# A change to a kernel

A Trainium2 kernel in raw Bass. Each change is traced through the code before it is run; then its result is given, and at the end why.

## The inputs

From the reference program:

~~~python
kernel_name = 'mk_perceiver_d1_seqx_r4_97f606'
~~~

The reference program's inputs, by name, type and shape:

~~~text
x: float32 [1, 128, 256]
ctx_1024: float32 [1, 12544, 256]
L0_xattn_Wq: float32 [256, 256]
L0_xattn_bq: float32 [256]
L0_xattn_Wk: float32 [256, 256]
L0_xattn_bk: float32 [256]
L0_xattn_Wv: float32 [256, 256]
L0_xattn_bv: float32 [256]
L0_xattn_Wo: float32 [256, 256]
L0_xattn_bo: float32 [256]
L0_attn_in_proj_w: float32 [1024, 256]
L0_attn_in_proj_b: float32 [1024]
L0_attn_conv_w: float32 [512, 1, 4]
L0_attn_conv_b: float32 [512]
L0_attn_dt_w: float32 [512, 512]
L0_attn_dt_b: float32 [512]
L0_attn_b_w: float32 [512, 512]
L0_attn_c_w: float32 [512, 512]
L0_attn_A_log: float32 [512]
L0_attn_D_param: float32 [512]
L0_attn_out_w: float32 [256, 512]
L0_attn_out_b: float32 [256]
L0_ffn_W_exp: float32 [256, 1024]
L0_ffn_b_exp: float32 [1024]
L0_ffn_up_weights: float32 [10, 512, 2, 2]
L0_ffn_up_bias: float32 [1024]
L0_ffn_down_weights: float32 [10, 512, 2, 2]
L0_ffn_W_con: float32 [1024, 256]
L0_ffn_b_con: float32 [256]
L0_ffn_down_bias: float32 [256]
~~~

## The kernel

This version passes the check below. Parts that the changes do not touch are left out, as marked.

~~~python
from contextlib import ExitStack
import concourse.bass as bass
from concourse import mybir
F32 = mybir.dt.float32
F32R = mybir.dt.float32r
ALU = mybir.AluOpType
ACT = mybir.ActivationFunctionType
AX_X = mybir.AxisListType.X
P = 128
D = 256
DC = D // P
NQ = 128
# ... lines 13 to 16 left out
CT = 2
CK = TK * CT
NCH = NK // CK
GP = 4
VW = 32
STACK = 3
K_COPIES = 2 * GP
ONE_ROW = 32 * STACK
INNER = 512
IC = INNER // P
TAPS = 4
HID = 1024
HC = HID // P
STAGES = 10
LN_EPS = 1e-5
# ... lines 32 to 38 stand in the diff
        def sb(name, shape, dt=F32):
            return ctx.enter_context(nc.sbuf_tensor(name, shape, dt))
        def pb(name, shape, dt=F32):
            return ctx.enter_context(nc.psum_tensor(name, shape, dt))
        def sem(name):
            return ctx.enter_context(nc.semaphore(name))
        ident = sb("ident", [P, P])
        side = sb("side", [P, 2])
        x_tok = sb("x_tok", [P, D])
        xn_tok = sb("xn_tok", [P, D])
        xn_T = sb("xn_T", [P, DC, NQ])
        stats = sb("stats", [P, 6])
# ... lines 51 to 61 left out
        bk = sb("bk", [P, 2])
        bv2 = sb("bv2", [P, CT, D])
        bo = sb("bo", [P, D])
        q_T = sb("q_T", [P, 2, NQ])
        q_hi = sb("q_hi", [P, 2, 2, NQ], F32R)
        q_lo = sb("q_lo", [P, 2, 2, NQ], F32R)
        q_stack = sb("q_stack", [P, 2, GP, 2, NQ], F32R)
# ... lines 69 to 71 left out
        k_hi = [sb(f"k_hi{i}", [P, 2, CK], F32R) for i in range(2)]
        k_stack = [sb(f"k_stack{i}", [P, 2, GP, CK], F32R) for i in range(2)]
        v_sb = [sb(f"v_sb{i}", [P, CT, H, VW]) for i in range(2)]
        probs = [sb(f"probs{i}", [P, 8, NQ]) for i in range(4)]
        mx = sb("mx", [P, H])
        neg_max = sb("neg_max", [H, NQ], F32R)
        acc_sb = sb("acc_sb", [P, 4, NQ])
        r_sum = sb("r_sum", [P, H])
        attn = sb("attn", [P, D])
        attn_T = sb("attn_T", [P, DC, NQ])
# ... lines 82 to 87 left out
        in_w = sb("in_w", [P, DC, 2 * INNER])
        in_b = sb("in_b", [P, 2 * IC])
        conv_w = sb("conv_w", [P, IC, TAPS])
        conv_b = sb("conv_b", [P, IC])
        dt_w = sb("dt_w", [P, IC, INNER])
        b_w = sb("b_w", [P, IC, INNER])
        c_w = sb("c_w", [P, IC, INNER])
        dt_b = sb("dt_b", [P, IC])
        a_log = sb("a_log", [P, IC])
        neg_a = sb("neg_a", [P, IC])
        d_par = sb("d_par", [P, IC])
        out_w = sb("out_w", [P, IC, D])
        out_b = sb("out_b", [P, D])
        xb = sb("xb", [P, IC, TAPS - 1 + NQ])
        u = sb("u", [P, IC, NQ])
        (z_tanh, gate, conv, c_tanh, d_u, dt_x, dt_a, dt_e) = (
            probs[i // 2][:, i % 2 * IC:(i % 2 + 1) * IC, :] for i in range(8))
        (b_t, c_t, decay, states, y_mix) = (
            sb(n, [P, IC, NQ]) for n in ("b_t", "c_t", "decay", "states", "y_mix"))
        half_in_b = sb("half_in_b", [P, IC])
        half_conv_w = sb("half_conv_w", [P, IC, TAPS])
        half_conv_b = sb("half_conv_b", [P, IC])
# ... lines 110 to 125 left out
        acc = pb("acc", [P, 4, NQ])
        scores = [pb(f"scores{i}", [P, 2 * 512]) for i in range(2)]
        k_ps = [pb(f"k_ps{i}", [P, 2, CK]) for i in range(2)]
        v_ps = pb("v_ps", [P, CT, D])
# ... lines 130 to 134 left out
        wk_split, wv_split = sem("wk_split"), sem("wv_split")
        split_hi, split = sem("split_hi"), sem("split")
        k_done, v_done = sem("k_done"), sem("v_done")
        k_hi_done, k_lo_done = sem("k_hi_done"), sem("k_lo_done")
# ... lines 139 to 147 left out
        acc_copied, acc_turned, attn_ready, attn_turned, attn_T_ready, wo_done, x1_ready = (sem(n) for n in (
            "acc_copied", "acc_turned", "attn_ready", "attn_turned", "attn_T_ready", "wo_done", "x1_ready"))
        in_done_x, in_done_z, halved, conv_ready, conv_tanhed, z_tanhed, u_ready = (sem(n) for n in (
            "in_done_x", "in_done_z", "halved", "conv_ready", "conv_tanhed", "z_tanhed", "u_ready"))
        dt_done, b_done, c_done, dt_abs, dt_log, dt_arg, decay_ready, b_ready, c_ready, neg_a_ready = (
            sem(n) for n in ("dt_done", "b_done", "c_done", "dt_abs", "dt_log", "dt_arg", "decay_ready",
# ... lines 154 to 159 left out
        (g_raw, g_hi, g_split, g_k, g_k_hi, g_k_copied, g_k_lo, g_scored, g_read, g_v, g_v_ready, g_exped,
         g_weighed, g_turned, g_shift, g_shift_in, g_zeroed, g_acc_copied, g_acc_turned, g_attn,
         g_attn_turned, g_attn_T, g_wo_done, g_maxed) = (sem("g_" + n) for n in (
             "raw", "hi", "split", "k", "k_hi", "k_copied", "k_lo", "scored", "read", "v", "v_ready", "exped",
             "weighed", "turned", "shift", "shift_in", "zeroed", "acc_copied", "acc_turned", "attn",
             "attn_turned", "attn_T", "wo_done", "maxed"))
        g_step = sem("g_step")
        butterfly = sem("butterfly")
        rows_in = sem("rows_in")
        b_half, b_turned, b_whole, b_placed = sem("b_half"), sem("b_turned"), sem("b_whole"), sem("b_placed")
        butterflies_done = sem("butterflies_done")
        e_turned, e_copied = sem("e_turned"), sem("e_copied")
        dve_step, act_step = sem("dve_step"), sem("act_step")
        def row_on_all(name):
# ... lines 174 to 181 stand in the diff
            def later(self, n):
                return Chunk(self.c + n, (self.par + n) % 2, self.nth + (n + self.par) // 2,
                             None if self.number is None else self.number + n)
            def has(self, n):
                return self.number is None or self.number + n <= LAST
        def peeled(c):
            return Chunk(c, c % 2, c // 2 + 1, c)
        def over_chunks(eng, step):
            step(peeled(0))
            with eng.Fori(0, (NCH - 5) // 2) as n:
                step(Chunk(2 * n + 1, 1, n + 1))
                step(Chunk(2 * n + 2, 0, n + 2))
            for c in range(NCH - 4, NCH):
                step(peeled(c))
# ... lines 196 to 206 left out
        def _(sp):
# ... lines 208 to 212 left out
            def copy_k_hi(par, copied):
                for r in range(2):
                    for j in range(GP):
                        sp.dma_start(k_stack[par][32 * r:32 * r + 32, :, j, :].bitcast(F32),
                                     k_hi[par][32 * j:32 * j + 32, :, :].bitcast(F32)).then_inc(copied, 16)
# ... lines 218 to 227 left out
            load_context(peeled(0))
            sp.dma_start(bk[:, :], A["bk"]).then_inc(wk_in, 16)
# ... lines 230 to 232 left out
            load_context(peeled(1))
# ... lines 234 to 236 left out
            load_context(peeled(2))
            stack_k(peeled(0))
            sp.wait_ge(q_ready, 4)
            for j in range(GP):
# ... lines 241 to 245 left out
            load_context(peeled(3))
            stack_k(peeled(1))
            sp.dma_start(wo[:, :, :], A["wo"]).then_inc(wo_in, 16)
            sp.dma_start(bo[:, :], row_on_all("bo")).then_inc(wo_in, 16)
            def load_late():
                for to, name in ((in_w, "in_w"), (conv_w, "conv_w")):
                    sp.dma_start(to[:, :, :], A[name]).then_inc(mixer_in, 16)
                for to, name in ((in_b, "in_b"), (conv_b, "conv_b"), (dt_b, "dt_b"), (a_log, "a_log"),
                                 (d_par, "d_par")):
                    sp.dma_start(to[:, :], A[name]).then_inc(mixer_in, 16)
                for to, name in ((dt_w, "dt_w"), (b_w, "b_w"), (c_w, "c_w"), (out_w, "out_w")):
                    sp.dma_start(to[:, :, :], A[name]).then_inc(mixer_w_in, 16)
# ... lines 258 to 261 left out
            def step(k):
                if k.has(4):
                    load_context(k.later(4))
                if k.has(2):
                    stack_k(k.later(2))
                if k.number == LAST - 2:
                    load_late()
            over_chunks(sp, step)
# ... lines 270 to 291 left out
        def _(pe):
            def times_wk(par):
                terms = ((wk_hi, c_hi), (wk_lo, c_hi), (wk_hi, c_lo))
                for g in range(2):
                    n = 0
                    for w, c in terms:
                        for kc in range(DC):
                            last = pe.matmul(k_ps[par][:, g, :], w[:, kc, g * P:(g + 1) * P],
                                             c[par][:, kc, :], start=(n == 0), stop=(n == 5))
                            n += 1
                return last
            def project_k(k):
                pe.wait_ge(split, k.c + 1)
                wait_from(pe, k_lo_done, k.c - 1, k, 2)
                times_wk(k.par).then_inc(k_done, 1)
            def times_wv(par):
                terms = ((c_hi, wv_hi), (c_hi, wv_lo), (c_lo, wv_hi))
                for t in range(CT):
                    n = 0
                    for c, w in terms:
                        for kc in range(DC):
                            last = pe.matmul(v_ps[:, t, :], c[par][:, kc, t * TK:(t + 1) * TK],
                                             w[:, kc, :], start=(n == 0), stop=(n == 5))
                            n += 1
                return last
            def project_v(k):
                pe.wait_ge(split, k.c + 1)
                wait_from(pe, v_ready, k.c, k, 1)
                times_wv(k.par).then_inc(v_done, 1)
            def times_q(par, i):
                t, g = i // 2, i % 2
                for j in range(GP):
                    last = pe.matmul(scores[i % 2][:, j * 2 * NQ:(j + 1) * 2 * NQ],
                                     k_stack[par][:, g, j, t * TK:(t + 1) * TK],
                                     q_stack[:, g, j, :, :], start=True, stop=True)
                return last
            def score(k, i):
                if i == 0:
                    pe.wait_ge(stacked[k.par], 16 * K_COPIES * k.nth)
                    pe.wait_ge(k_lo_done, k.c + 1)
# ... lines 332 to 341 left out
            def scores_by_query(b):
                for i in range(4):
                    g, j, s = b // 2, 2 * (b % 2) + i // 2, i % 2
                    last = pe.matmul(scores[b % 2][:, i * CK:(i + 1) * CK], q_stack[0:ONE_ROW, g, j, s, :],
                                     k_stack[0][0:ONE_ROW, g, j, :], start=True, stop=True)
                return last
            def out_attention(copied, turned, ready, a_turned, a_ready, done, between=lambda: None):
                pe.wait_ge(copied, 1)
                for b in range(4):
                    last = pe.transpose(scores[0][:, b * P:(b + 1) * P], acc_sb[:, b, :], ident[:, :])
                last.then_inc(turned, 1)
                pe.wait_ge(ready, 1)
                for kc in range(DC):
                    last = pe.transpose(scores[1][:, kc * NQ:(kc + 1) * NQ], attn[:, kc * P:(kc + 1) * P],
                                        ident[:, :])
                last.then_inc(a_turned, 1)
                between()
                pe.wait_ge(a_ready, 1)
                pe.wait_ge(wo_in, 32)
                for kc in range(DC):
                    last = pe.matmul(v_ps[:, 0, :], attn_T[:, kc, :], wo[:, kc, :],
                                     start=(kc == 0), stop=(kc == DC - 1))
                last.then_inc(done, 1)
            pe.wait_ge(consts_in, 32)
            def keep_warm(n):
                for _ in range(n):
                    pe.matmul(acc[:, :, :].rearrange("p a q -> p (a q)"), wk_hi[:, 0, 0:P],
                              k_stack[0][:, 0, 0:2, :].rearrange("p j n -> p (j n)"), start=True, stop=True)
            def turn_normed(nth, to):
                pe.wait_ge(xn_ready, nth)
                for kc in range(DC):
                    last = pe.transpose(to[:, kc * NQ:(kc + 1) * NQ], xn_tok[:, kc * P:(kc + 1) * P],
# ... lines 374 to 376 left out
            turn_normed(1, scores[0])
            pe.wait_ge(wk_split, 1)
            project_k(peeled(0))
            pe.wait_ge(wq_in, 32)
            for g in range(2):
                for kc in range(DC):
                    last = pe.matmul(scores[1][:, g * NQ:(g + 1) * NQ], wq[:, kc, g * P:(g + 1) * P],
                                     xn_T[:, kc, :], start=(kc == 0), stop=(kc == DC - 1))
            last.then_inc(q_done, 1)
            pe.wait_ge(k_hi_done, 1)
            pe.wait_ge(q_ready, 2)
            for j in range(GP):
                pair = slice(32 * j, 32 * j + 32)
                for g in range(2):
                    for s in range(2):
                        at = 512 * (j % 2) + (2 * g + s) * TK
# ... lines 393 to 403 stand in the diff
            pe.wait_ge(pool_const, 1)
            def step(k):
                for t in range(CT):
                    for i in (2 * t, 2 * t + 1):
                        if k.number != 0 or t > 0:
                            pe.wait_ge(exped, 4 * k.c + i - 1)
                        score(k, i)
                    if t == 0 and k.number != 0:
                        for i in (2, 3):
                            weigh(k.later(1), i)
                    if t == 1:
# ... lines 415 to 417 left out
                    if t == 0 and k.has(2):
                        project_k(k.later(2))
                    if t == 1 and k.has(1):
                        project_v(k.later(1))
            over_chunks(pe, step)
            for i in (2, 3):
                pe.wait_ge(exped, 4 * LAST + i + 1)
                weigh(peeled(LAST), i)
            def turn_ok():
                pe.wait_ge(ok_ready, 1)
                pe.transpose(scores[1][0:1, 512:512 + P], ok_row[:, :], ident[:, :]).then_inc(ok_turned, 1)
            out_attention(acc_copied, acc_turned, attn_ready, attn_turned, attn_T_ready, wo_done, turn_ok)
            def general():
# ... lines 431 to 442 left out
                pe.wait_ge(g_zeroed, 1)
                with pe.Fori(0, NCH) as n:
                    pe.wait_ge(g_split, n + (NCH + 1))
                    times_wk(0).then_inc(g_k, 1)
                    times_wv(0).then_inc(g_v, 1)
                    pe.wait_ge(g_k_copied, 16 * K_COPIES * n + 16 * K_COPIES * (NCH + 1))
                    pe.wait_ge(g_k_lo, n + (NCH + 1))
                    pe.wait_ge(g_v_ready, n + 1)
                    for i in range(4):
                        times_q(0, i).then_inc(g_scored, 1)
                        pe.wait_ge(g_exped, 4 * n + (i + 1))
# ... lines 454 to 489 stand in the diff
                last = pe.matmul(k_ps[0][:, 0, :], y_mix[:, kc, :], out_w[:, kc, :],
                                 start=(kc == 0), stop=(kc == IC - 1))
            last.then_inc(out_proj_done, 1)
            keep_warm(WARM[3])
            turn_normed(3, scores[1])
            for m in range(HC):
                for kc in range(DC):
                    last = pe.matmul(scores[0][:, m * NQ:(m + 1) * NQ], up_y[kc][:, m * P:(m + 1) * P],
                                     xn_T[:, kc, :], start=(kc == 0), stop=(kc == DC - 1))
                if m % 4 == 3:
                    last.then_inc(h_done, 1)
            pe.wait_ge(e_copied, 4)
            keep_warm(WARM[4])
            for m in range(HC):
                pe.wait_ge(gelu_ready, m // 4 + 1)
                last = pe.matmul(k_ps[1][:, 0, :], gelu[:, m, :], e_con[m // 4][:, m % 4, :],
# ... lines 506 to 508 left out
        def _(act):
            def round_k(par):
                for g in range(2):
                    last = act.activation(k_hi[par][:, g, :], k_ps[par][:, g, :], ACT.Identity,
                                          bias=bk[:, g:g + 1])
                return last
            def k_high(k):
                act.wait_ge(k_done, k.c + 1)
                wait_from(act, stacked[k.par], 16 * K_COPIES * (k.nth - 1), k, 2)
                round_k(k.par).then_inc(k_hi_done, 1)
            def exp_scores(i):
                return act.activation(probs[i][:, :, :].rearrange("p h q -> p (h q)"), scores[i % 2][:, :],
                                      ACT.Exp, scale=DH ** -0.5)
            def negate_maxima():
                return act.activation(neg_max[:, :], acc[0:H, 0, :], ACT.Copy, scale=-1.0)
            def root(nth):
# ... lines 525 to 530 stand in the diff
            act.wait_ge(pool_const, 1)
            for r in (0, 2):
                for j in range(GP):
                    act.activation(q_stack[32 * r:32 * r + 32, :, j, :, :], q_hi[32 * j:32 * j + 32, :, :, :],
                                   ACT.Copy).then_inc(q_hi_stacked, 1)
            act.wait_ge(max_turned, 1)
            negate_maxima().then_inc(shift_ready, 1)
            k_high(peeled(1))
            def step(k):
                for i in range(4):
                    act.wait_ge(scored, 4 * k.c + i + 1)
                    if k.number != 0:
                        act.wait_ge(weighed, 4 * k.c + i - 3)
                    exp_scores(i).then_inc(exped, 1)
                    if i == 1 and k.has(2):
                        k_high(k.later(2))
# ... lines 547 to 552 stand in the diff
                    round_k(0).then_inc(g_k_hi, 1)
                act.wait_ge(g_turned, 1)
                negate_maxima().then_inc(g_shift, 1)
                with act.Fori(0, NCH) as n:
                    act.wait_ge(g_k, n + (NCH + 1))
                    round_k(0).then_inc(g_k_hi, 1)
                    for i in range(4):
                        act.wait_ge(g_scored, 4 * n + (4 * NCH + i + 1))
# ... lines 561 to 571 stand in the diff
            act.activation(half_conv_w[:, :, :], conv_w[:, :, :], ACT.Copy, scale=0.5).then_inc(halved, 1)
            act.activation(half_conv_b[:, :], conv_b[:, :], ACT.Copy, scale=0.5).then_inc(halved, 1)
            act.activation(neg_a[:, :], a_log[:, :], ACT.Exp).then_inc(act_step, 1)
            act.wait_ge(act_step, 1)
            act.activation(neg_a[:, :], neg_a[:, :], ACT.Copy, scale=-1.0).then_inc(neg_a_ready, 1)
            for half in range(2):
                act.wait_ge(conv_ready, half + 1)
                act.activation(c_tanh[:, 2 * half:2 * half + 2, :], conv[:, 2 * half:2 * half + 2, :],
                               ACT.Tanh).then_inc(conv_tanhed, 1)
# ... lines 581 to 596 stand in the diff
            act.wait_ge(c_done, 1)
            act.activation(c_t[:, :, :].rearrange("p e n -> p (e n)"),
                           v_ps[:, :, :].rearrange("p t n -> p (t n)"), ACT.Tanh).then_inc(c_ready, 1)
            root(3)
            for half in range(2):
                act.wait_ge(h_ready, half + 1)
                act.activation(gelu[:, 4 * half:4 * half + 4, :], h_pre[:, 4 * half:4 * half + 4, :],
                               ACT.Gelu).then_inc(gelu_ready, 1)
        @block.vector
        def _(dve):
            steps = {dve_step: 0, g_step: 0}
            def chain(ins, step=dve_step):
                steps[step] += 1
                ins.then_inc(step, 1)
                dve.wait_ge(step, steps[step])
            def split_weights(hi, lo, w):
                chain(dve.tensor_copy(hi[:, :, :], w[:, :, :]))
                return dve.tensor_tensor(lo[:, :, :], w[:, :, :], hi[:, :, :], ALU.subtract)
            def high_context(par):
                return dve.tensor_copy(c_hi[par][:, :, :], raw[par][:, :, :])
            def low_context(par):
                return dve.tensor_tensor(c_lo[par][:, :, :], raw[par][:, :, :], c_hi[par][:, :, :],
                                         ALU.subtract)
            def split_context(k):
                dve.wait_ge(raw_in[k.par], 16 * k.nth)
                if k.number is None or k.number >= 2:
                    dve.wait_ge(k_done, k.c - 1)
                    dve.wait_ge(v_done, k.c - 1)
# ... lines 625 to 643 stand in the diff
                                         bv2[:, :, :].rearrange("p t (h d) -> p (t h) d", d=DH), ALU.add)
            def v_out(k):
                dve.wait_ge(v_done, k.c + 1)
                wait_from(dve, weighed, 4 * k.c - 4, k, 2)
                add_bv(k.par).then_inc(v_ready, 1)
            def chunk_maxima(b, to):
                return dve.tensor_reduce(to[:, 4 * b:4 * b + 4],
                                         scores[b % 2][:, :].rearrange("p (h n) -> p h n", h=4), AX_X, ALU.max)
            def layer_norm(src, nth, ps, between=lambda: None):
                chain(dve.bn_stats(stats[:, :], src[:, :]))
                chain(dve.bn_aggr(mv[:, :], stats[:, :]))
                dve.tensor_scalar(var[:, :], mv[:, 1:2], LN_EPS, None, ALU.add).then_inc(var_ready, 1)
                dve.wait_ge(std_ready, nth)
                chain(dve.reciprocal(rstd[:, :], std[:, :]))
                chain(dve.scalar_tensor_tensor(out=newton[:, :], in0=rstd[:, :], scalar=var[:, 0:1],
                                               in1=rstd[:, :], op0=ALU.mult, op1=ALU.mult))
                chain(dve.tensor_scalar(newton[:, :], newton[:, :], -0.5, 1.5, ALU.mult, ALU.add))
                chain(dve.tensor_tensor(rstd[:, :], rstd[:, :], newton[:, :], ALU.mult))
                dve.tensor_scalar(xn_tok[:, :], src[:, :], mv[:, 0:1], rstd[:, 0:1],
                                  ALU.subtract, ALU.mult).then_inc(xn_ready, 1)
                between()
                dve.wait_ge(xn_turned, nth)
                dve.tensor_copy(xn_T[:, :, :], ps[:, 0:DC * NQ].rearrange("p (k n) -> p k n", k=DC)
                                ).then_inc(xn_T_ready, 1)
            def first_splits():
                dve.wait_ge(wk_in, 32)
                split_weights(wk_hi, wk_lo, wk).then_inc(wk_split, 1)
                split_context(peeled(0))
            dve.wait_ge(x_in, 16)
            layer_norm(x_tok, 1, scores[0], first_splits)
            dve.wait_ge(wv_in, 48)
            split_weights(wv_hi, wv_lo, wv).then_inc(wv_split, 1)
            split_context(peeled(1))
# ... lines 677 to 679 left out
            for g in range(2):
                chain(dve.tensor_scalar(q_T[:, g, :], scores[1][:, g * NQ:(g + 1) * NQ], bq[:, g:g + 1],
                                        None, ALU.add))
            for s in range(2):
                dve.tensor_scalar(q_hi[:, :, s, :], q_T[:, :, :], side[:, s:s + 1], None,
                                  ALU.mult).then_inc(q_ready, 1)
            dve.wait_ge(q_ready, 2)
            for s in range(2):
                dve.scalar_tensor_tensor(out=q_lo[:, :, s, :], in0=q_T[:, :, :], scalar=side[:, s:s + 1],
                                         in1=q_hi[:, :, s, :], op0=ALU.mult,
                                         op1=ALU.subtract).then_inc(q_ready, 1)
            for j in range(GP):
                dve.wait_ge(max_scored, j + 1)
                dve.tensor_reduce(mx[:, :].rearrange("p (g j s) -> p j g s", g=2, j=GP)[:, j, :, :],
                                  scores[j // 2][:, 512 * (j % 2):512 * (j % 2) + 512]
                                  .rearrange("p (g s n) -> p g s n", g=2, s=2),
                                  AX_X, ALU.max).then_inc(max_read, 1)
            k_low(peeled(0))
            v_out(peeled(0))
            split_context(peeled(2))
# ... lines 700 to 708 stand in the diff
            dve.wait_ge(b_half, 1)
            dve.transpose(up_b_T[:, :], up_b[:, :]).then_inc(b_turned, 1)
# ... lines 711 to 725 stand in the diff
                chain(dve.tensor_scalar(ok[:, :], heads[:, :, DH], SUM_LIMIT, None, ALU.is_le))
# ... lines 727 to 736 stand in the diff
                    high_context(0).then_inc(g_hi, 1)
                    dve.wait_ge(g_hi, nth)
                    low_context(0).then_inc(g_split, 1)
                chain(dve.memset(mx[:, :], LOWEST), g_step)
                with dve.Fori(0, NCH) as n:
                    split_next(n + 1)
                    dve.wait_ge(g_k_hi, n + 1)
                    rest_of_k(0).then_inc(g_k_lo, 1)
                    for b in range(4):
                        dve.wait_ge(g_scored, 4 * n + (b + 1))
                        chunk_maxima(b, ok).then_inc(g_maxed, 1)
# ... lines 748 to 751 left out
                dve.memset(acc[:, :, :], 0.0).then_inc(g_zeroed, 1)
                with dve.Fori(0, NCH) as n:
                    split_next(n + (NCH + 1))
                    dve.wait_ge(g_k_hi, n + (NCH + 1))
                    rest_of_k(0).then_inc(g_k_lo, 1)
                    dve.wait_ge(g_v, n + 1)
                    add_bv(0).then_inc(g_v_ready, 1)
                    dve.wait_ge(g_weighed, 4 * n + 4)
                out_attention(g_acc_turned, g_attn, g_attn_turned, g_attn_T, g_wo_done, g_step)
            unless_ok(dve, general)
            layer_norm(x1, 2, scores[1])
# ... lines 763 to 774 stand in the diff
                        src = xb[:, e, tap:tap + NQ]
                        w = half_conv_w[:, e, tap:tap + 1]
                        if tap == 0:
                            last = dve.tensor_scalar(conv[:, e, :], src, w, half_conv_b[:, e:e + 1],
                                                     ALU.mult, ALU.add)
                        else:
                            last = dve.scalar_tensor_tensor(out=conv[:, e, :], in0=src, scalar=w,
# ... lines 782 to 816 stand in the diff
                    last = dve.tensor_tensor_scan(states[:, e, :], decay[:, e, :], b_t[:, e, :], 0.0,
                                                  ALU.mult, ALU.subtract)
                chain(last)
                chain(dve.tensor_tensor(states[:, es, :], states[:, es, :], gate[:, es, :], ALU.mult))
            dve.wait_ge(c_ready, 1)
            for es in halves:
                chain(dve.tensor_tensor(states[:, es, :], states[:, es, :], c_t[:, es, :], ALU.mult))
                dve.tensor_tensor(y_mix[:, es, :], states[:, es, :], d_u[:, es, :], ALU.add).then_inc(y_ready, 1)
            dve.wait_ge(out_proj_done, 1)
            chain(dve.tensor_tensor(x2[:, :], x2[:, :], k_ps[0][:, 0, :], ALU.add))
            layer_norm(x2, 3, scores[1])
            dve.wait_ge(ffn_in, 48)
            dve.wait_ge(b_placed, 64)
            chain(dve.tensor_tensor(up_bias[:, :], up_bias[:, :], up_b_col[:, :], ALU.add))
            chain(dve.tensor_tensor(x2[:, :], x2[:, :], out_bias[:, 0, :], ALU.add))
            chain(dve.tensor_tensor(x2[:, :], x2[:, :], out_bias[:, 1, :], ALU.add))
            for half in range(2):
                dve.wait_ge(h_done, half + 1)
                ms = slice(4 * half, 4 * half + 4)
                dve.tensor_tensor(h_pre[:, ms, :], scores[0][:, 512 * half:512 * half + 512]
                                  .rearrange("p (m n) -> p m n", m=4),
                                  up_bias[:, ms].unsqueeze(2).broadcast_to([P, 4, NQ]),
                                  ALU.add).then_inc(h_ready, 1)
            dve.wait_ge(con_done, 1)
            dve.tensor_tensor(y_out[:, :], x2[:, :], k_ps[1][:, 0, :], ALU.add).then_inc(y_out_ready, 1)
        @block.gpsimd
        def _(pool):
            steps = [0]
            def chain(ins):
                steps[0] += 1
                ins.then_inc(butterfly, 1)
                pool.wait_ge(butterfly, steps[0])
            for t in k_stack + [q_stack]:
# ... lines 850 to 852 left out
            for t in k_stack:
# ... lines 854 to 866 left out
            def bias_stages(y, stages, ended):
                for s in stages:
                    for a in range(2):
                        last = pool.tensor_tensor(up_bp[:, a, :], y[:, :], up_bw[:, s, a, :], ALU.mult)
# ... lines 871 to 873 left out
                    for a in range(2):
                        p_v = up_bp[:, a, :].rearrange(split_pairs, i=2, s=2 ** (s % 5))
                        last = pool.tensor_tensor(y_v[:, :, a, :], p_v[:, :, 0, :], p_v[:, :, 1, :], ALU.add)
# ... lines 877 to 888 left out
            for n, (_, _, s, slabs) in enumerate(plan):
# ... lines 890 to 892 left out
                for y in slabs:
                    for a in range(2):
                        last = pool.tensor_tensor(prod[a][:, :], y[:, :], stage_w[n % 2][:, a, :], ALU.mult)
                    chain(last)
                    y_v = y[:, :].rearrange("p (b i s) -> p b i s", i=2, s=2 ** s)
                    for a in range(2):
                        p_v = prod[a][:, :].rearrange("p (b i s) -> p b i s", i=2, s=2 ** s)
                        last = pool.tensor_tensor(y_v[:, :, a, :], p_v[:, :, 0, :], p_v[:, :, 1, :], ALU.add)
                    if n == len(plan) - 1 and y is slabs[-1]:
                        last.then_inc(butterflies_done, 1)
                        pool.wait_ge(butterflies_done, 1)
# ... lines 904 to 911 left out
def kernel(**inputs):
# ... lines 913 to 933 left out
    arrays = {
# ... lines 935 to 940 left out
        "bq": cols(get[at + "bq"]), "bk": cols(get[at + "bk"]),
        "bv": get[at + "bv"], "bo": get[at + "bo"],
        "in_w": rows(get[mix + "in_proj_w"].T), "in_b": cols(get[mix + "in_proj_b"]),
        "conv_w": rows(get[mix + "conv_w"][:, 0, :]), "conv_b": cols(get[mix + "conv_b"]),
        "dt_w": rows(get[mix + "dt_w"].T), "dt_b": cols(get[mix + "dt_b"]),
        "b_w": rows(get[mix + "b_w"].T), "c_w": rows(get[mix + "c_w"].T),
# ... lines 947 to 958 left out
    A["out"] = nc.dram_tensor("out_dram", (1, NQ, D), F32, kind="ExternalOutput").ap()
# ... lines 960 to 962 left out
~~~

## The check

Each version is built for the chip and then run in the instruction-level simulator with its race detector on. The run must end, and the outputs must be finite and agree with the reference within bounds. A version can fail by a data race, a semaphore race, a deadlock, NaN or inf, wrong values, a read of memory that it has not written, or a refusal by the build. The simulator fills memory that was never written with NaN and refuses most reads of bytes that still belong to an earlier tile.

## Change 1, to the kernel above

~~~diff
--- before.py
+++ after.py
@@ -32,7 +32,7 @@
 SUM_LIMIT = 1e30
 SUM_LEAST = 1e-10
 LOWEST = -3e38
-WARM = (12, 20, 8, 10, 2)
+WARM = (6, 10, 20, 10, 2)
 assert NCH * CK == NK and NCH % 2 == 1 and H * DH == D and 4 * 32 == P
 def perceiver_block(nc: bass.Bass, A):
     with ExitStack() as ctx:
@@ -174,8 +174,13 @@
             return A[name].partition_broadcast(P)
         def per_channel(tile, n, width):
             return tile[:, 0:n].unsqueeze(2).broadcast_to([P, n, width])
+        in_ps = [scores[0][:, 0:256], scores[1][:, 512:768], scores[0][:, 512:768], scores[0][:, 768:1024]]
+        dt_ps = [scores[1][:, 0:256], scores[0][:, 0:256]]
+        b_ps = [scores[1][:, 512:768], scores[1][:, 768:1024]]
+        c_ps = [v_ps[:, t, :] for t in range(2)]
         block = ctx.enter_context(nc.Block())
         LAST = NCH - 1
+        PAIRS = [(g, j) for g in range(2) for j in range(GP)]
         class Chunk:
             def __init__(self, c, par, nth, number=None):
                 self.c, self.par, self.nth, self.number = c, par, nth, number
@@ -393,11 +398,11 @@
                         last = pe.matmul(scores[j // 2][:, at:at + TK], q_hi[pair, g, s, :],
                                          k_hi[0][pair, g, 0:TK], start=True, stop=True)
                 last.then_inc(max_scored, 1)
-            pe.wait_ge(wv_split, 1)
-            project_v(peeled(0))
             project_k(peeled(1))
             pe.wait_ge(max_read, GP)
             pe.transpose(acc[0:H, 0, :], mx[:, :], ident[:, :]).then_inc(max_turned, 1)
+            pe.wait_ge(wv_split, 1)
+            project_v(peeled(0))
             pe.wait_ge(q_hi_stacked, 2 * GP)
             pe.wait_ge(q_lo_stacked, 16 * GP)
             pe.wait_ge(shift_in, 16)
@@ -454,36 +459,45 @@
                         times_probs(0, i).then_inc(g_weighed, 1)
                 out_attention(g_acc_copied, g_acc_turned, g_attn, g_attn_turned, g_attn_T, g_wo_done)
             unless_ok(pe, general)
-            pe.wait_ge(butterflies_done, 1)
-            for b in range(4):
-                if b >= 2:
-                    pe.wait_ge(e_copied, b - 1)
+            def turn_e_con(b):
                 for i in range(4):
                     m, s = 2 * b + i // 2, i % 2
                     last = pe.transpose(k_ps[b % 2][:, i // 2, s * P:(s + 1) * P],
                                         down_y[s][:, m * P:(m + 1) * P], ident[:, :])
                 last.then_inc(e_turned, 1)
+            pe.wait_ge(butterflies_done, 1)
+            turn_e_con(0)
+            turn_e_con(1)
             keep_warm(WARM[0])
             turn_normed(2, scores[1])
             pe.wait_ge(mixer_in, 16 * 7)
             for e in range(2 * IC):
                 for kc in range(DC):
-                    last = pe.matmul(scores[0][:, e * NQ:(e + 1) * NQ], in_w[:, kc, e * P:(e + 1) * P],
+                    last = pe.matmul(in_ps[e // 2][:, e % 2 * NQ:(e % 2 + 1) * NQ], in_w[:, kc, e * P:(e + 1) * P],
                                      xn_T[:, kc, :], start=(kc == 0), stop=(kc == DC - 1))
-                if e == IC - 1:
+                if e in (1, 3):
                     last.then_inc(in_done_x, 1)
             last.then_inc(in_done_z, 1)
+            for b in (2, 3):
+                pe.wait_ge(e_copied, b - 1)
+                turn_e_con(b)
             keep_warm(WARM[1])
             pe.wait_ge(mixer_w_in, 16 * 5)
-            for w, to, done in ((dt_w, scores[1][:, 0:512], dt_done), (b_w, scores[1][:, 512:1024], b_done),
-                                (c_w, v_ps[:, :, :].rearrange("p t n -> p (t n)"), c_done)):
-                for kc in range(IC):
-                    pe.wait_ge(u_ready, kc // 2 + 1)
-                    for e in range(IC):
-                        last = pe.matmul(to[:, e * NQ:(e + 1) * NQ], w[:, kc, e * P:(e + 1) * P], u[:, kc, :],
-                                         start=(kc == 0 and e == 0), stop=(kc == IC - 1),
+            def inner(w, to, kcs, es, starts=(0,)):
+                for e in es:
+                    for kc in kcs:
+                        last = pe.matmul(to[e // 2][:, e % 2 * NQ:(e % 2 + 1) * NQ], w[:, kc, e * P:(e + 1) * P],
+                                         u[:, kc, :], start=(kc == 0 and e in starts), stop=(kc == IC - 1),
                                          skip_group_check=True)
-                last.then_inc(done, 1)
+                return last
+            pe.wait_ge(u_ready, 1)
+            inner(dt_w, dt_ps, (0, 1), range(IC), (0, 2))
+            inner(b_w, b_ps, (0, 1), range(IC))
+            pe.wait_ge(u_ready, 2)
+            for half in range(2):
+                inner(dt_w, dt_ps, (2, 3), (2 * half, 2 * half + 1)).then_inc(dt_done, 1)
+            inner(b_w, b_ps, (2, 3), range(IC)).then_inc(b_done, 1)
+            inner(c_w, c_ps, range(IC), range(IC)).then_inc(c_done, 1)
             keep_warm(WARM[2])
             for kc in range(IC):
                 pe.wait_ge(y_ready, kc // 2 + 1)
@@ -525,6 +539,7 @@
                 act.wait_ge(var_ready, nth)
                 act.activation(std[:, :], var[:, :], ACT.Sqrt).then_inc(std_ready, 1)
             root(1)
+            act.preload_act_table_set("exp_and_others")
             act.wait_ge(wk_in, 32)
             k_high(peeled(0))
             act.wait_ge(q_ready, 2)
@@ -547,6 +562,7 @@
             over_chunks(act, step)
             act.wait_ge(weighed, 4 * NCH)
             act.activation(acc_sb[:, :, :], acc[:, :, :], ACT.Copy).then_inc(acc_copied, 1)
+            act.preload_act_table_set("sqrt_and_others")
             def general():
                 with act.Fori(0, NCH) as n:
                     act.wait_ge(g_k, n + 1)
@@ -561,11 +577,14 @@
                         exp_scores(i).then_inc(g_exped, 1)
                 act.wait_ge(g_weighed, 4 * NCH)
                 act.activation(acc_sb[:, :, :], acc[:, :, :], ACT.Copy).then_inc(g_acc_copied, 1)
+                act.preload_act_table_set("sqrt_and_others")
             unless_ok(act, general)
-            for b in range(4):
+            def copy_e_con(b):
                 act.wait_ge(e_turned, b + 1)
                 act.activation(e_con[b // 2][:, 2 * (b % 2):2 * (b % 2) + 2, :], k_ps[b % 2][:, :, :],
                                ACT.Copy).then_inc(e_copied, 1)
+            copy_e_con(0)
+            copy_e_con(1)
             root(2)
             act.wait_ge(mixer_in, 16 * 7)
             act.activation(half_in_b[:, :], in_b[:, IC:2 * IC], ACT.Copy, scale=0.5).then_inc(halved, 1)
@@ -581,16 +600,23 @@
             act.wait_ge(in_done_z, 1)
             act.wait_ge(halved, 1)
             for e in range(IC):
-                last = act.activation(z_tanh[:, e, :], scores[0][:, (IC + e) * NQ:(IC + e + 1) * NQ], ACT.Tanh,
+                last = act.activation(z_tanh[:, e, :], in_ps[2 + e // 2][:, e % 2 * NQ:(e % 2 + 1) * NQ], ACT.Tanh,
                                       scale=0.5, bias=half_in_b[:, e:e + 1])
             last.then_inc(z_tanhed, 1)
+            copy_e_con(2)
+            copy_e_con(3)
             act.preload_act_table_set("natural_log_exp_and_others")
-            act.wait_ge(dt_abs, 1)
-            act.activation(dt_e[:, :, :], dt_a[:, :, :], ACT.Exp, scale=-1.0).then_inc(act_step, 1)
-            act.wait_ge(act_step, 2)
-            act.activation(dt_e[:, :, :], dt_e[:, :, :], ACT.Ln, bias=1.0).then_inc(dt_log, 1)
-            act.wait_ge(dt_arg, 1)
-            act.activation(decay[:, :, :], dt_x[:, :, :], ACT.Exp).then_inc(decay_ready, 1)
+            halves = [slice(2 * half, 2 * half + 2) for half in range(2)]
+            for half, es in enumerate(halves):
+                act.wait_ge(dt_abs, half + 1)
+                act.activation(dt_e[:, es, :], dt_a[:, es, :], ACT.Exp, scale=-1.0).then_inc(act_step, 1)
+            for half, es in enumerate(halves):
+                act.wait_ge(act_step, half + 2)
+                act.activation(dt_e[:, es, :], dt_e[:, es, :], ACT.Ln, bias=1.0).then_inc(dt_log, 1)
+            act.preload_act_table_set("exp_and_others")
+            for half, es in enumerate(halves):
+                act.wait_ge(dt_arg, half + 1)
+                act.activation(decay[:, es, :], dt_x[:, es, :], ACT.Exp).then_inc(decay_ready, 1)
             act.wait_ge(b_done, 1)
             act.activation(b_t[:, :, :].rearrange("p e n -> p (e n)"), scores[1][:, 512:1024],
                            ACT.Tanh).then_inc(b_ready, 1)
@@ -625,19 +651,23 @@
                 high_context(k.par).then_inc(split_hi, 1)
                 dve.wait_ge(split_hi, k.c + 1)
                 low_context(k.par).then_inc(split, 1)
-            def rest_of_k(par):
-                for g in range(2):
-                    for j in range(GP):
-                        pair = slice(32 * j, 32 * j + 32)
-                        last = dve.scalar_tensor_tensor(
-                            out=k_stack[par][64:96, g, j, :], in0=k_ps[par][pair, g, :],
-                            scalar=bk[pair, g:g + 1], in1=k_hi[par][pair, g, :],
-                            op0=ALU.add, op1=ALU.subtract)
+            def rest_of_k(par, head_pairs=PAIRS):
+                for g, j in head_pairs:
+                    pair = slice(32 * j, 32 * j + 32)
+                    last = dve.scalar_tensor_tensor(
+                        out=k_stack[par][64:96, g, j, :], in0=k_ps[par][pair, g, :],
+                        scalar=bk[pair, g:g + 1], in1=k_hi[par][pair, g, :],
+                        op0=ALU.add, op1=ALU.subtract)
                 return last
-            def k_low(k):
+            def k_low_begin(k):
                 dve.wait_ge(k_hi_done, k.c + 1)
                 wait_from(dve, scored, 4 * k.c - 4, k, 2)
-                rest_of_k(k.par).then_inc(k_lo_done, 1)
+                rest_of_k(k.par, PAIRS[:6])
+            def k_low_end(k):
+                rest_of_k(k.par, PAIRS[6:]).then_inc(k_lo_done, 1)
+            def k_low(k):
+                k_low_begin(k)
+                k_low_end(k)
             def add_bv(par):
                 return dve.tensor_tensor(v_sb[par][:, :, :, 0:DH].rearrange("p t h d -> p (t h) d"),
                                          v_ps[:, :, :].rearrange("p t (h d) -> p (t h) d", d=DH),
@@ -700,9 +730,11 @@
             k_low(peeled(1))
             def step(k):
                 if k.has(2):
-                    k_low(k.later(2))
+                    k_low_begin(k.later(2))
                 if k.has(3):
                     split_context(k.later(3))
+                if k.has(2):
+                    k_low_end(k.later(2))
                 if k.has(1):
                     v_out(k.later(1))
             over_chunks(dve, step)
@@ -711,15 +743,18 @@
             dve.wait_ge(wo_in, 32)
             chain(dve.tensor_tensor(x_bo[:, :], x_tok[:, :], bo[:, :], ALU.add))
             heads = scores[0][:, 0:512].rearrange("p (h c) -> p h c", c=VW)
-            def out_attention(turned, ready, a_turned, a_ready, done, step, between=lambda: None):
+            def out_attention(turned, ready, a_turned, a_ready, done, step, *between):
                 dve.wait_ge(turned, 1)
                 chain(dve.reciprocal(r_sum[:, :], heads[:, :, DH]), step)
                 dve.tensor_tensor(attn[:, :].rearrange("p (h d) -> p h d", d=DH), heads[:, :, 0:DH],
                                   per_channel(r_sum, H, DH), ALU.mult).then_inc(ready, 1)
-                between()
+                for part in between[:1]:
+                    part()
                 dve.wait_ge(a_turned, 1)
                 dve.tensor_copy(attn_T[:, :, :], scores[1][:, 0:DC * NQ].rearrange("p (k n) -> p k n", k=DC)
                                 ).then_inc(a_ready, 1)
+                for part in between[1:]:
+                    part()
                 dve.wait_ge(done, 1)
                 chain(dve.tensor_tensor(x1[:, :], x_bo[:, :], v_ps[:, 0, :], ALU.add), step)
             def check_sums():
@@ -727,10 +762,11 @@
                 chain(dve.scalar_tensor_tensor(out=ok[:, :], in0=heads[:, :, DH], scalar=SUM_LEAST,
                                                in1=ok[:, :], op0=ALU.is_ge, op1=ALU.mult))
                 dve.tensor_reduce(ok_row[:, :], ok[:, :], AX_X, ALU.min).then_inc(ok_ready, 1)
+            def make_flag():
                 dve.wait_ge(ok_turned, 1)
                 chain(dve.tensor_reduce(ok_all[:, :], scores[1][0:1, 512:512 + P], AX_X, ALU.min))
                 dve.tensor_copy(ok_flag[:, :], ok_all[:, :]).then_inc(ok_known, 1)
-            out_attention(acc_turned, attn_ready, attn_turned, attn_T_ready, wo_done, dve_step, check_sums)
+            out_attention(acc_turned, attn_ready, attn_turned, attn_T_ready, wo_done, dve_step, check_sums, make_flag)
             def general():
                 def split_next(nth):
                     dve.wait_ge(g_raw, 16 * nth)
@@ -763,12 +799,16 @@
             dve.wait_ge(mixer_in, 16 * 7)
             dve.wait_ge(pool_const, 1)
             dve.wait_ge(halved, 3)
-            dve.wait_ge(in_done_x, 1)
             halves = [slice(2 * half, 2 * half + 2) for half in range(2)]
+            def half_u(half):
+                es = halves[half]
+                dve.wait_ge(conv_tanhed, half + 1)
+                dve.scalar_tensor_tensor(out=u[:, es, :], in0=c_tanh[:, es, :], scalar=1.0,
+                                         in1=conv[:, es, :], op0=ALU.add, op1=ALU.mult).then_inc(u_ready, 1)
             for half, es in enumerate(halves):
+                dve.wait_ge(in_done_x, half + 1)
                 chain(dve.tensor_tensor(xb[:, es, TAPS - 1:],
-                                        scores[0][:, 256 * half:256 * half + 256]
-                                        .rearrange("p (e n) -> p e n", e=2),
+                                        in_ps[half].rearrange("p (e n) -> p e n", e=2),
                                         in_b[:, es].unsqueeze(2).broadcast_to([P, 2, NQ]), ALU.add))
                 for tap in range(TAPS):
                     for e in (2 * half, 2 * half + 1):
@@ -782,35 +822,36 @@
                                                             in1=conv[:, e, :], op0=ALU.mult, op1=ALU.add)
                     if tap < TAPS - 1:
                         chain(last)
+                    if half == 1 and tap == 1:
+                        half_u(0)
                 last.then_inc(conv_ready, 1)
-            for half, es in enumerate(halves):
-                dve.wait_ge(conv_tanhed, half + 1)
-                dve.scalar_tensor_tensor(out=u[:, es, :], in0=c_tanh[:, es, :], scalar=1.0,
-                                         in1=conv[:, es, :], op0=ALU.add, op1=ALU.mult).then_inc(u_ready, 1)
+            half_u(1)
             dve.wait_ge(mixer_w_in, 16 * 5)
             chain(dve.tensor_tensor(x2[:, :], x1[:, :], out_b[:, :], ALU.add))
             dve.wait_ge(z_tanhed, 1)
             chain(dve.tensor_scalar(gate[:, :, :], z_tanh[:, :, :], 0.5, 0.5, ALU.mult, ALU.add))
             dve.wait_ge(u_ready, 2)
             chain(dve.tensor_tensor(d_u[:, :, :], u[:, :, :], per_channel(d_par, IC, NQ), ALU.mult))
-            dve.wait_ge(dt_done, 1)
-            chain(dve.tensor_tensor(dt_x[:, :, :], scores[1][:, 0:512].rearrange("p (e n) -> p e n", e=IC),
-                                    per_channel(dt_b, IC, NQ), ALU.add))
-            dve.scalar_tensor_tensor(out=dt_a[:, :, :], in0=dt_x[:, :, :], scalar=-1.0, in1=dt_x[:, :, :],
-                                     op0=ALU.mult, op1=ALU.max).then_inc(dt_abs, 1)
+            for half, es in enumerate(halves):
+                dve.wait_ge(dt_done, half + 1)
+                chain(dve.tensor_tensor(dt_x[:, es, :], dt_ps[half].rearrange("p (e n) -> p e n", e=2),
+                                        dt_b[:, es].unsqueeze(2).broadcast_to([P, 2, NQ]), ALU.add))
+                dve.scalar_tensor_tensor(out=dt_a[:, es, :], in0=dt_x[:, es, :], scalar=-1.0,
+                                         in1=dt_x[:, es, :], op0=ALU.mult, op1=ALU.max).then_inc(dt_abs, 1)
             chain(dve.tensor_tensor(d_u[:, :, :], d_u[:, :, :], gate[:, :, :], ALU.mult))
-            dve.wait_ge(dt_log, 1)
-            dve.wait_ge(dt_abs, 1)
-            chain(dve.scalar_tensor_tensor(out=dt_x[:, :, :], in0=dt_x[:, :, :], scalar=0.0, in1=dt_e[:, :, :],
-                                           op0=ALU.max, op1=ALU.add))
             dve.wait_ge(neg_a_ready, 1)
-            dve.scalar_tensor_tensor(out=dt_x[:, :, :], in0=dt_x[:, :, :], scalar=1e-4,
-                                     in1=per_channel(neg_a, IC, NQ), op0=ALU.add,
-                                     op1=ALU.mult).then_inc(dt_arg, 1)
+            for half, es in enumerate(halves):
+                dve.wait_ge(dt_abs, half + 1)
+                dve.wait_ge(dt_log, half + 1)
+                chain(dve.scalar_tensor_tensor(out=dt_x[:, es, :], in0=dt_x[:, es, :], scalar=0.0,
+                                               in1=dt_e[:, es, :], op0=ALU.max, op1=ALU.add))
+                dve.scalar_tensor_tensor(out=dt_x[:, es, :], in0=dt_x[:, es, :], scalar=1e-4,
+                                         in1=neg_a[:, es].unsqueeze(2).broadcast_to([P, 2, NQ]),
+                                         op0=ALU.add, op1=ALU.mult).then_inc(dt_arg, 1)
             dve.wait_ge(b_ready, 1)
             chain(dve.tensor_tensor(b_t[:, :, :], b_t[:, :, :], u[:, :, :], ALU.mult))
-            dve.wait_ge(decay_ready, 1)
-            for es in halves:
+            for half, es in enumerate(halves):
+                dve.wait_ge(decay_ready, half + 1)
                 chain(dve.scalar_tensor_tensor(out=b_t[:, es, :], in0=decay[:, es, :], scalar=1.0,
                                                in1=b_t[:, es, :], op0=ALU.subtract, op1=ALU.mult))
                 for e in range(es.start, es.stop):
~~~

### Trace

1. Hunks in order.
- `WARM` changes to (6, 10, 20, 10, 2); these matmuls write only `acc`.
- New views: `in_ps`, `dt_ps`, `b_ps` over the scores banks, `c_ps` over `v_ps`, plus `PAIRS`.
- PE: `project_v(peeled(0))` moves behind `project_k(peeled(1))` and the `mx` transpose.
- PE: `turn_e_con` is split, with b = 2, 3 after the input projection; `in_done_x` now counts 2; dt/b/c matmuls are reordered by `inner`; `dt_done` counts 2.
- ACT: table preloads, `copy_e_con` split in two, and Exp/Ln/decay by halves.
- DVE: `k_low` is split around `split_context`; `make_flag` moves after the `attn_T` copy; `half_u(0)` goes inside the conv loop; dt work goes by halves.

2. Banks. `scores[i]` is 1024 fp32 per partition, so two banks of 2 KiB each: A0, A1 for i = 0 and B0, B1 for i = 1. `in_ps` is A0, B1, A1, A1. `dt_ps` is B0, A0. `b_ps` is both halves of B1. `c_ps` is the single `v_ps` bank (2 × 256 fp32). No tensor is added, and every slice is 256 columns, matching `e % 2 * NQ` with NQ = 128.

3. Start of PE. Does the moved `project_v(0)` block anyone? `project_k(1)` needs `split` 2; DVE reaches `split_context(peeled(1))` right after `wv_split`, with no k or v wait for number 1. DVE's maxima need only `max_scored`. Its first printed `v_done` need is `v_out(peeled(0))`, after all GP `max_read` increments, which release PE. ACT's `negate_maxima` needs `max_turned`, now sooner. `split_context(peeled(2))` still waits for `v_done` 1 before overwriting `c_hi[0]`. No cycle.

4. Split `k_low`. DVE step k first waits `k_hi_done` k+3 and `scored` 4(k+2)-4 = 4k+4, then `split_context(k+3)` waits for `k_done` and `v_done` at k+2. For k = 0: `scored` 4, `v_done` 2. PE issues `project_v(1)` at t = 1 of step 0; it needs `split` 2 and `v_ready` 1, both earlier. Does PE need `k_lo_done` 3 by then? `project_k(2)` waits `k_lo_done` 1; scoring chunk 1 needs 2. The delayed third increment is first needed in step 2. A middle trip, k = 5: DVE holds increment 8 while waiting `v_done` 7; PE's step 5 needs at most `k_lo_done` 6. At the end, `has(3)` fails before `has(2)`, so begin and end run together. The six begin operations carry no increment, but the increment is on a later operation of the same queue; the Trainium skill's PSUM page calls the VectorE queue strict FIFO. Six plus two pairs cover all eight.

5. Could ACT overwrite `k_hi[par]` while `k_low_end` reads it? `k_high(k+4)` needs `k_done` k+5, whose matmul waited for `k_lo_done` k+3, which is the delayed increment itself. `k_ps[par]` is held by the same wait.

6. `make_flag`. PE: attention transposes into B0, then `turn_ok` waits `ok_ready` and writes B1, then waits `a_ready`. DVE: `check_sums` gives `ok_ready`, then copies B0 and increments `a_ready`, then waits `ok_turned`. The B0 read and B1 write may overlap, but in different banks. The general call passes no extra part, so `between[:1]` is empty.

7. e_con. PE turns 0 and 1 without a wait, into `k_ps[0]` and `k_ps[1]`. ACT copies both before `root(2)`. After the projection PE needs `e_copied` 1 and 2, already posted before LN 2 could finish. ACT takes 2 and 3 after `z_tanh`; PE posts `e_turned` 3, 4 without needing `u`. No cycle. `out_w` later writes `k_ps[0]` after `y_ready`; that follows `c_ready`, an ACT operation behind copy 2 on a FIFO queue. The final use waits `e_copied` 4 in full.

8. Input projection. e = 0, 1 fill A0, then `in_done_x` 1; e = 2, 3 fill B1, then 2; e = 4..7 fill A1, then `in_done_z`. DVE reads A0 while PE writes B1, and B1 while PE writes A1: separate banks. ACT reads A1 after `in_done_z`, and nothing writes A1 until the h projection.

9. Conv order. At half 1, tap 1, `half_u(0)` waits `conv_tanhed` 1. ACT gets it from `conv_ready` 1, posted at the end of half 0. `last` is reassigned at taps 2 and 3, so `conv_ready` 2 is on the final tap. No deadlock. `u_ready` 1 comes after the chained `xb` read of B1, which matters next.

10. PE dt and b. After `u_ready` 1, dt e = 0 kc 0 starts B0, e = 2 kc 0 starts A0; e = 1, 3 find cleared bits and overwrite, as the PSUM page of the Trainium skill describes. Was A0 still being read? Half 0's `xb` add precedes `u_ready` 1. B1, written by b, had its DVE read chained before that too (step 9). B0 held `xn_T`'s transposes, and the LN 2 copy is earlier in DVE order. b starts B1 once at e = 0, and its kc 2, 3 pass never starts again. c starts `v_ps` once. Each `stop` is at kc 3.

11. Second pass. dt half 0 completes in B0, `dt_done` 1; DVE reads B0 while PE writes A0. `dt_done` 2 then frees A0 for DVE while PE writes B1. kc 2, 3 read `u` half 1, behind `u_ready` 2. No shared bank.

12. ACT halves. `act_step` holds 1 after `neg_a`; the two Exp give 2 and 3, awaited as `half + 2`. `dt_log`, `dt_arg`, `decay_ready` count 1, 2 and each reader waits `half + 1`. DVE's in-place `dt_x` update is chained before the second operation. ACT needs `dt_abs` 2 before any Ln, and DVE posts both before needing `dt_log`. B1 is read for `b_t` after `b_done`. `dt_b[:, es]` and `neg_a[:, es]` broadcast to [P, 2, 128], matching.

13. Tables. `exp_and_others` holds Exp and Tanh, with Copy as filler; in the general branch the Sqrt set precedes Exp, and the skill states that loads are placed before activations needing them. The sqrt set is preloaded before the branch and again at the general branch's exit. Values are unaffected by what is printed.

14. Weighing. The riskiest new access is the early b matmul into B1, closed by `half_u(0)` standing after the chained half 1 `xb` read. The delayed `k_lo_done` is closed by step 4. The omitted lines of `turn_normed` and `wait_from` stay unseen. The forecast is that the run completes with correct values.

Verdict before the run: it passes the check (chance of passing: 87 in 100).

### Result

The version passed the check.

## Why change 1 passed

A near version failed with a data race:

~~~text
PsumBankConflict: PSUM bank conflict (core 0): DVE READ(scores0) and the earlier PE WRITE(scores0) both use PSUM bank 1, partitions 0-31, and nothing orders them: the earlier instruction is PE instruction #3584 and engine DVE is only synchronized with PE instructions through #3580.
Prior Instruction I-1176 :  PE Matmult out=[dt.float32@scores0_set+384:[[1024, 128], [1, 128]]] in=[dt.float32@xn_T_set+128:[[256, 128], [1, 128]], dt.float32@in_w_set+1408:[[2048, 128], [1, 128]]] start_tensor_calc=False stop_tensor_calc=True tile_size=(128, 128) tile_position=(0, 0)  update:S[in_done_x]++1
[cut]
~~~

From that version to this one (the hunks that bear on the fault; one other is left out):

~~~diff
--- before.py
+++ after.py
@@ -175,4 +175,8 @@
         def per_channel(tile, n, width):
             return tile[:, 0:n].unsqueeze(2).broadcast_to([P, n, width])
+        in_ps = [scores[0][:, 0:256], scores[1][:, 512:768], scores[0][:, 512:768], scores[0][:, 768:1024]]
+        dt_ps = [scores[1][:, 0:256], scores[0][:, 0:256]]
+        b_ps = [scores[1][:, 512:768], scores[1][:, 768:1024]]
+        c_ps = [v_ps[:, t, :] for t in range(2)]
         block = ctx.enter_context(nc.Block())
         LAST = NCH - 1
@@ -470,5 +474,5 @@
             for e in range(2 * IC):
                 for kc in range(DC):
-                    last = pe.matmul(scores[0][:, e * NQ:(e + 1) * NQ], in_w[:, kc, e * P:(e + 1) * P],
+                    last = pe.matmul(in_ps[e // 2][:, e % 2 * NQ:(e % 2 + 1) * NQ], in_w[:, kc, e * P:(e + 1) * P],
                                      xn_T[:, kc, :], start=(kc == 0), stop=(kc == DC - 1))
                 if e in (1, 3):
@@ -480,19 +484,18 @@
             keep_warm(WARM[1])
             pe.wait_ge(mixer_w_in, 16 * 5)
-            c_ps = v_ps[:, :, :].rearrange("p t n -> p (t n)")
-            def inner(w, to, kcs, es):
+            def inner(w, to, kcs, es, starts=(0,)):
                 for e in es:
                     for kc in kcs:
-                        last = pe.matmul(to[:, e * NQ:(e + 1) * NQ], w[:, kc, e * P:(e + 1) * P], u[:, kc, :],
-                                         start=(kc == 0 and e == 0), stop=(kc == IC - 1),
+                        last = pe.matmul(to[e // 2][:, e % 2 * NQ:(e % 2 + 1) * NQ], w[:, kc, e * P:(e + 1) * P],
+                                         u[:, kc, :], start=(kc == 0 and e in starts), stop=(kc == IC - 1),
                                          skip_group_check=True)
                 return last
             pe.wait_ge(u_ready, 1)
-            inner(dt_w, scores[1][:, 0:512], (0, 1), range(IC))
-            inner(b_w, scores[1][:, 512:1024], (0, 1), range(IC))
+            inner(dt_w, dt_ps, (0, 1), range(IC), (0, 2))
+            inner(b_w, b_ps, (0, 1), range(IC))
             pe.wait_ge(u_ready, 2)
             for half in range(2):
-                inner(dt_w, scores[1][:, 0:512], (2, 3), (2 * half, 2 * half + 1)).then_inc(dt_done, 1)
-            inner(b_w, scores[1][:, 512:1024], (2, 3), range(IC)).then_inc(b_done, 1)
+                inner(dt_w, dt_ps, (2, 3), (2 * half, 2 * half + 1)).then_inc(dt_done, 1)
+            inner(b_w, b_ps, (2, 3), range(IC)).then_inc(b_done, 1)
             inner(c_w, c_ps, range(IC), range(IC)).then_inc(c_done, 1)
             keep_warm(WARM[2])
@@ -806,6 +809,5 @@
                 dve.wait_ge(in_done_x, half + 1)
                 chain(dve.tensor_tensor(xb[:, es, TAPS - 1:],
-                                        scores[0][:, 256 * half:256 * half + 256]
-                                        .rearrange("p (e n) -> p e n", e=2),
+                                        in_ps[half].rearrange("p (e n) -> p e n", e=2),
                                         in_b[:, es].unsqueeze(2).broadcast_to([P, 2, NQ]), ALU.add))
                 for tap in range(TAPS):
@@ -833,6 +835,5 @@
             for half, es in enumerate(halves):
                 dve.wait_ge(dt_done, half + 1)
-                chain(dve.tensor_tensor(dt_x[:, es, :], scores[1][:, 256 * half:256 * half + 256]
-                                        .rearrange("p (e n) -> p e n", e=2),
+                chain(dve.tensor_tensor(dt_x[:, es, :], dt_ps[half].rearrange("p (e n) -> p e n", e=2),
                                         dt_b[:, es].unsqueeze(2).broadcast_to([P, 2, NQ]), ALU.add))
                 dve.scalar_tensor_tensor(out=dt_a[:, es, :], in0=dt_x[:, es, :], scalar=-1.0,
~~~

The easiest place to break is the early `in_done_x`: DVE starts on the first x half while PE still projects the second. The new line `in_ps = [scores[0][:, 0:256], scores[1][:, 512:768], ...]` puts the halves in different banks, so after `dve.wait_ge(in_done_x, half + 1)` DVE reads a bank PE has finished with.

In the near version both halves lay in `scores[0][:, 0:512]`, one 2 KiB bank. The message names the PE write at `scores0_set+384` with `in_w_set+1408` = 1024 + 384, so e = 3, kc = 1, carrying the second `in_done_x`. DVE is synchronized only through #3580, four matmuls before #3584, which fits e = 1, kc = 1 and the first increment. The DVE instruction is not printed; it is likely the half 0 `xb` add over columns 0 to 255. The columns are disjoint, but the bank is shared. The rule stands in the message and in the PSUM page: two engines on one bank and quadrant must be ordered, whatever the address. The page reports a real `PSUM_COLLISION` for such pairs.

`dt_ps` does the same for `dt_done`: the near version's second dt half shared bank B0 with the read of the first (that pair not run to a message). Since dt now spans two banks, `starts` (0, 2) clears the bits once in each.

The trace in hindsight. Step 8 decided it: A0 is read while B1 is written, then B1 while A1 is written. Steps 10 and 11 close the matching dt case and the reuse of A0 and B1. Step 14 ranked the early b matmul into B1 first; that risk is real and closed, but the near run points at the projection that step 8 closed.

Step 7 is false in "PE turns 0 and 1 without a wait": `pe.wait_ge(butterflies_done, 1)` stands before them; only an `e_copied` wait is absent.

Steps 3 to 5 rest partly on the left-out body of `wait_from`. Step 4 also infers completion from a strict FIFO queue, which the page does not spell out. The pass settles these for the simulator, not for the chip.

To carry over. When a PSUM result is released in parts so that a reader starts while PE still writes the rest, check that the parts lie in different banks (or at least different quadrants), and that each bank and quadrant of an accumulation gets its own `start`, or (trn2 only) is memset to 0 with no `start` on any matmul.
